# A change to a kernel

A Trainium2 kernel in raw Bass. Each change is traced through the code before it is run; then its result is given, and at the end why.

## The inputs

From the reference program:

~~~python
kernel_name = 'mk_flamingo_gated_d4_seqx_r8_5fb62d'
~~~

The reference program's inputs, by name, type and shape:

~~~text
x: float32 [4, 256, 256]
itok_BxS_13_99985: int32 [4, 256]
ctx_2048: float32 [4, 256, 256]
mask_Bx1xSxS_fk0: float32 [4, 1, 256, 256]
g_xattn: float32 [4]
g_ffn: float32 [4]
L0_ffn_gate_w: float32 [32, 256]
L0_ffn_Wg: float32 [32, 256, 96]
L0_ffn_Wu: float32 [32, 256, 96]
L0_ffn_Wd: float32 [32, 96, 256]
L0_ffn_cWg: float32 [16, 256, 128]
L0_ffn_cWu: float32 [16, 256, 128]
L0_ffn_cWd: float32 [16, 128, 256]
L1_xattn_Wq: float32 [256, 256]
L1_xattn_bq: float32 [256]
L1_xattn_Wkv: float32 [256, 512]
L1_xattn_bkv: float32 [512]
L1_xattn_Wp: float32 [256, 256]
L1_xattn_bp: float32 [256]
L1_ffn_gate_weight: float32 [128, 256]
L1_ffn_gate_up_proj: float32 [48, 192, 256]
L1_ffn_down_proj: float32 [48, 256, 96]
L1_ffn_old_to_new: int32 [128]
L2_xattn_Wq: float32 [256, 256]
L2_xattn_Wk: float32 [256, 256]
L2_xattn_Wv: float32 [256, 256]
L2_xattn_Wo: float32 [256, 256]
L2_xattn_gate: float32 [1, 32, 1, 1]
L2_ffn_gate_w: float32 [2, 256]
L2_ffn_w_gate: float32 [2, 1024, 256]
L2_ffn_w_up: float32 [2, 1024, 256]
L2_ffn_w_down: float32 [2, 256, 1024]
L3_ffn_w_gate: float32 [256, 8]
L3_ffn_w_gate_up: float32 [8, 256, 256]
L3_ffn_w_down: float32 [8, 128, 256]
L3_ffn_w_sh_gate_up: float32 [256, 1024]
L3_ffn_w_sh_down: float32 [512, 256]
~~~

## The kernel

This version passes the check below. Parts that the changes do not touch are left out, as marked.

~~~python
from contextlib import ExitStack
import numpy as np
import concourse.bass as bass
from concourse import mybir
F32 = mybir.dt.float32
F16 = mybir.dt.float16
I16 = mybir.dt.int16
I32 = mybir.dt.int32
ALU = mybir.AluOpType
ACT = mybir.ActivationFunctionType
AX = mybir.AxisListType
RMAX = bass.bass_isa.ReduceOp.max
P = 128
D = 256
KT = D // P
B, S = 4, 256
T = B * S
# ... lines 18 to 27 stand in the diff
RING = 4
# ... lines 29 to 39 stand in the diff
WS = 64.0
CS = 256.0
HS = 16.0
GS = 256.0
KS = 64.0
XW = 1.0 / (XS * WS)
# ... lines 46 to 75 left out
ADAPTER_VALUE_LAG = 10
ADAPTER_HEADS = (0, 2, 1, 3)
# ... lines 78 to 85 stand in the diff
            return ctx.enter_context(nc.sbuf_tensor(name, shape, dt))
        def sem(name):
            return ctx.enter_context(nc.semaphore(name))
        s2_all = ctx.enter_context(nc.psum_tensor("s2_all", [P, 6, 512], F32))
        bank = [s2_all[:, i, :] for i in range(6)]
# ... lines 91 to 95 left out
        xn = sb("xn", [P, NT, D])
        xt_hi = sb("xt_hi", [P, KT, T], F16)
        xt_lo = sb("xt_lo", [P, KT, T], F16)
        c_hi = sb("c_hi", [P, KT, T], F16)
        c_lo = sb("c_lo", [P, KT, T], F16)
# ... lines 101 to 104 left out
        w_in = sb("w_in", [P, RING, 3 * D])
        w_hi = sb("w_hi", [P, RING, 3 * D], F16)
        w_lo = sb("w_lo", [P, RING, 3 * D], F16)
        sel = sb("sel", [P, SEL_BLOCKS * P], F16)
        cwt = sb("cwt", [P, T], F16)
        ffbuf = sb("ffbuf", [P, 3 * T])
# ... lines 111 to 113 left out
        hid_hi = sb("hid_hi", [P, 2, HALF], F16)
        hid_lo = sb("hid_lo", [P, 2, HALF], F16)
        ident = sb("ident", [P, P])
        ident16 = sb("ident16", [P, P], F16)
        zeros16 = sb("zeros16", [P, HALF], F16)
        g_raw = sb("g_raw", [P, LAYERS])
        g_tanh = sb("g_tanh", [P, LAYERS])
# ... lines 121 to 127 left out
        ws_col = sb("ws_col", [P, 1])
        scratch = sb("scratch", [P, 3])
        weights = sb("weights", [P, NT, 64])
        wsplit = sb("wsplit", [P, NT, P], F16)
# ... lines 132 to 135 left out
        region = sb("region", [P, 6 * NT * D])
# ... lines 137 to 149 left out
        picks = region[:, o:o + NT * KEPT // 2].bitcast(F16).rearrange("p (t e) -> p t e", t=NT)
# ... lines 151 to 162 left out
        new_w = region[:, o:o + NT * KEPT].rearrange("p (t e) -> p t e", t=NT)
# ... lines 164 to 181 left out
        ag = sb("ag", [P, 16 * T], F16)
# ... lines 183 to 201 left out
        VC = L4_DIM + 1
# ... lines 203 to 205 left out
        ahl = region[:, 2 * R:2 * R + NT * NSPLIT * VC].bitcast(F16).rearrange("p (a t c) -> p a t c", a=2, t=NT)
        mask_sb = ffbuf[:, 0:2 * T].rearrange("p (b q k) -> p b q k", b=B, q=2)
        masked = ffbuf[:, 2 * T:3 * T].rearrange("p (s h k) -> p s h k", s=2, h=2)
        amax_f = small[:, 7, 8:16].rearrange("p (t h) -> p t h", t=2)
# ... lines 210 to 227 stand in the diff
        ln_std = sem("ln_std")
        ln_xn = sem("ln_xn")
# ... lines 230 to 232 left out
        w_land = [sem(f"w_land{j}") for j in range(RING)]
        w_split = sem("w_split")
        blk_done = sem("blk_done")
# ... lines 236 to 255 left out
        m_pick = sem("m_pick")
# ... lines 257 to 272 left out
        a4_ce = sem("a4_ce")
# ... lines 274 to 300 left out
        a4_alo = sem("a4_alo")
# ... lines 302 to 311 stand in the diff
        def n_split(k):
# ... lines 313 to 337 left out
        def _(sp):
# ... lines 339 to 357 left out
            def weight_blocks(it0, it1):
                with sp.Fori(it0, it1) as it:
                    for j in range(RING):
                        sp.wait_ge(w_split, it * RING + (j + 1 - RING))
                        sp.dma_start(w_in[:, j, :], w_blocks[bass.ds(it * RING + j, 1)].rearrange("a p n -> (a p) n")
                                     ).then_inc(w_land[j], 16)
# ... lines 364 to 389 left out
            def turn_probabilities4():
                for kind in (2, 1, 0):
                    turn_heads4(0, kind)
                for n in range(L4_ALL):
                    g, u = n // L4_UNITS, n % L4_UNITS
                    sp.wait_ge(a4_lo, n + 1)
                    if n >= P4T_BUFS:
                        sp.wait_ge(G[4, "pv"], n + 1 - P4T_BUFS)
                    sp.dma_start(p4_t[n % P4T_BUFS].rearrange("p (k q) -> p k q", k=NT), p4_hl[n % HL_BUFS],
                                 transpose=True).then_inc(p4_turned[n % HL_BUFS], 16)
                    if u % 4 == 2:
# ... lines 401 to 412 stand in the diff
        @block.gpsimd
        def _(pool):
            n_own = [0]
            def split(blk, j, l):
                used = (1 + PRODUCTS[l]) * D
                hi, lo, w = w_hi[:, j, 0:used], w_lo[:, j, 0:used], w_in[:, j, 0:used]
                nc.gpsimd.tensor_tensor(hi, w, ws_col[:, 0:1].broadcast_to([P, used]), ALU.mult).then_inc(s_g, 1)
                nc.gpsimd.tensor_scalar(w, w, WS, None, ALU.mult).then_inc(s_g, 1)
                pool.wait_ge(s_g, blk * 2 + 2)
                nc.gpsimd.tensor_tensor(lo, w, hi, ALU.subtract).then_inc(w_split, 1)
            def iteration(l, it, peeled):
                for j in range(RING):
                    pool.wait_ge(w_land[j], it * 16 + 16)
                    if not peeled:
                        pool.wait_ge(blk_done, (it - 1) * UNITS + (2 * j + 2))
                    split(it * RING + j, j, l)
            nc.gpsimd.memset(ws_col[:, :], WS).then_inc(s_gset, 1)
            pool.wait_ge(s_gset, 1)
            def ffn(l):
                first, blocks = FFN[l]
                it0, it1 = first // RING, (first + blocks) // RING
                if l == 0:
                    iteration(l, 0, True)
# ... lines 436 to 441 stand in the diff
                pool.wait_ge(a2_kv, 1)
                pool.wait_ge(a2_v16, 1)
                nc.gpsimd.memset(scratch[:, 2:3], 0.0).then_inc(G[2, "free"], 1)
                def stage(g, s, peeled):
# ... lines 446 to 449 left out
                    if not peeled:
                        pool.wait_ge(G[2, "pv"], g * L2_UNITS - L2_UNITS)
# ... lines 452 to 469 left out
            def attention4():
# ... lines 471 to 527 left out
                def adapter_maximum(m):
# ... lines 529 to 533 left out
                    pool.wait_ge(G[4, "chain"], m * 4 + 4)
# ... lines 535 to 537 left out
                    nc.gpsimd.tensor_scalar(amax_f.unsqueeze(3), src, -1.0 / AMAX, None, ALU.mult).then_inc(a4_piece, 1)
                    n_pieces[0] += 2
                    pool.wait_ge(a4_piece, n_pieces[0])
                    nc.gpsimd.tensor_tensor(dst[:, :, :, 25:26], amax_f.unsqueeze(3), dst[:, :, :, 24:25], ALU.subtract
# ... lines 542 to 551 stand in the diff
                n_pieces[0] += 6
                pool.wait_ge(a4_piece, n_pieces[0])
                for s in range(2):
# ... lines 555 to 564 stand in the diff
                pool.wait_ge(a4_ready, 2)
                for part in range(2):
                    stage_queries(0, part)
                for n in range(L4_ALL):
# ... lines 569 to 579 left out
                    if g + 2 < L4_GROUPS:
                        if u in (8, 9):
                            stage_keys(g + 2, 1, u - 8)
# ... lines 583 to 592 stand in the diff
                    pool.wait_ge(f6_wmax, 1)
                    nc.gpsimd.partition_all_reduce(cmax[:, 1, :], cmax[:, 0, :], P, RMAX).then_inc(f6_all, 1)
        @block.tensor
        def _(pe):
            def mm3(outp, pairs, first=True, last=True):
                steps = [(a, c) for a, b, c, d in pairs] + [(a, d) for a, b, c, d in pairs] + \
                        [(b, c) for a, b, c, d in pairs]
                for n, (lhs, rhs) in enumerate(steps):
                    m = nc.tensor.matmul(outp, lhs, rhs, start=(first and n == 0),
                                         stop=(last and n == len(steps) - 1), skip_group_check=True)
                return m
# ... lines 604 to 627 left out
            def turn_experts():
                pe.wait_ge(m_old, 1)
                for a in range(3):
                    for i in range(NT):
                        m = nc.tensor.transpose(bank16[4 + a][:, i * P:(i + 1) * P], old3[:, a, i, :], ident16[:, :])
                m.then_inc(m_oldt, 1)
# ... lines 634 to 649 left out
            def ffn(l):
                first, blocks = FFN[l]
                it0, it1 = first // RING, (first + blocks) // RING
                def gate_up(it, k, fresh):
                    s, h = k // 2, k % 2
                    if k % 2 == 0:
                        pe.wait_ge(w_split, it * RING + (k // 2 + 1))
                    if not fresh:
                        pe.wait_ge(s_hid, it * UNITS + (k - 1))
                    for a in range(PRODUCTS[l]):
                        pairs = [(w_hi[:, s, (2 * a + kk) * P:(2 * a + kk + 1) * P],
                                  w_lo[:, s, (2 * a + kk) * P:(2 * a + kk + 1) * P],
                                  xt_hi[:, kk, h * HALF:(h + 1) * HALF],
                                  xt_lo[:, kk, h * HALF:(h + 1) * HALF]) for kk in range(KT)]
                        m = mm3(bank[2 * h + a][:, :], pairs)
                    m.then_inc(s_gu, 1)
                def combine(it, k):
                    h = k % 2
                    pe.wait_ge(s_silu, it * UNITS + (k + 1))
                    c = it * (RING * P) + (k // 2 - first) * P
                    w = sel[:, c:c + P] if isinstance(c, int) else sel[:, bass.ds(c, P)]
                    nc.tensor.matmul(bank[2 * h + 2 - PRODUCTS[l]][:, :], w, cwt[:, h * HALF:(h + 1) * HALF],
                                     start=True, stop=True, skip_group_check=True).then_inc(s_cw, 1)
                def down(it, k):
                    s, h, d0 = k // 2, k % 2, PRODUCTS[l] * D
                    pe.wait_ge(s_hl, it * UNITS + (k + 1))
                    for t in range(4):
                        i = 4 * h + t
                        pair = (hid_hi[:, h, t * P:(t + 1) * P], hid_lo[:, h, t * P:(t + 1) * P],
                                w_hi[:, s, d0:d0 + D], w_lo[:, s, d0:d0 + D])
# ... lines 680 to 692 stand in the diff
                    nc.tensor.matmul(bank[b][:, :], zeros16[:, 0:P], zeros16[:, :], start=True, stop=True,
                                     skip_group_check=True)
# ... lines 695 to 706 left out
                iteration(it0, True, False)
                if it1 - it0 > 2:
                    with pe.Fori(it0 + 1, it1 - 1) as it:
# ... lines 710 to 715 stand in the diff
                def gate_up(n):
                    blk, h = first + n // 2, n % 2
                    s = blk % RING
                    if h == 0:
                        pe.wait_ge(w_split, blk + 1)
                    if n > 1:
                        pe.wait_ge(s_hid, 2 * first + n - 1)
                    for a in range(PRODUCTS[l]):
                        pairs = [(w_hi[:, s, (2 * a + kk) * P:(2 * a + kk + 1) * P],
                                  w_lo[:, s, (2 * a + kk) * P:(2 * a + kk + 1) * P],
                                  xt_hi[:, kk, h * HALF:(h + 1) * HALF],
                                  xt_lo[:, kk, h * HALF:(h + 1) * HALF]) for kk in range(KT)]
                        m = mm3(bank[2 * h + a][:, :], pairs)
                    m.then_inc(s_gu, 1)
                def down(n):
                    blk, h, d0 = first + n // 2, n % 2, PRODUCTS[l] * D
                    s = blk % RING
                    e, fresh, _ = expert_of(l, n // 2)
                    pe.wait_ge(s_hl, 2 * first + n + 1)
                    if fresh and e:
                        pe.wait_ge(s_acc, emptied(l, e - 1, h))
                    if n == 1 and l in ROUTER:
                        pe.wait_ge(s_lgr, {5: 1, 7: 2}[l])
                    for t in range(4):
                        i = 4 * h + t
                        pair = (hid_hi[:, h, t * P:(t + 1) * P], hid_lo[:, h, t * P:(t + 1) * P],
                                w_hi[:, s, d0:d0 + D], w_lo[:, s, d0:d0 + D])
                        m = mm3(bank[4 + i // 2][:, (i % 2) * D:(i % 2 + 1) * D], [pair], first=fresh and i % 2 == 0, last=False)
                    m.then_inc(blk_done, 1)
# ... lines 745 to 953 left out
            def fp8_gemm():
                for h in range(2):
# ... lines 956 to 963 left out
                    for i in range(4 * h, 4 * h + 4):
                        b = i // 2
                        for k in range(KT):
                            m = nc.tensor.matmul(bank[i][:, k * D:(k + 1) * D], xt_hi[:, k, i * P:(i + 1) * P],
                                                 cq6[:, k, b * D:(b + 1) * D], start=True, stop=True,
                                                 skip_group_check=True)
# ... lines 970 to 972 left out
            for l in range(NLAYERS):
                if l == 1:
# ... lines 975 to 986 stand in the diff
                    ffn_out(l)
# ... lines 988 to 994 left out
        def _(act):
# ... lines 996 to 1036 left out
            def ffn_out(l):
# ... lines 1038 to 1045 left out
                def hidden(n):
                    h = n % 2
                    act.wait_ge(s_hid, 2 * first + n + 1)
                    if n > 1:
                        act.wait_ge(blk_done, 2 * first + n - 1)
                    nc.scalar.activation(hid_hi[:, h, :], hid[:, h, :], ACT.Copy).then_inc(s_hh, 1)
                gate(0)
                if l == 5:
                    act.dma_start(ctx6.rearrange("p (k t) -> p k t", k=KT), ctxt).then_inc(f6_ctx, 16)
                for n in range(halves):
# ... lines 1056 to 1060 left out
                    if l == 0 and n < UNITS:
                        if n == 0:
# ... lines 1063 to 1068 stand in the diff
                    k, c = b // 2, slice((b % 2) * HALF, (b % 2 + 1) * HALF)
                    nc.scalar.activation(xt_hi[:, k, c], bank[b][:, :], ACT.Identity,
                                         scale=small[:, 3, 64 + k:65 + k] if l == 2 else CS).then_inc(G[l, "oh"], 1)
            def context4(n):
                for b in range(4):
                    act.wait_ge(a4_c, 4 * n + b + 1)
                    nc.scalar.activation((akn, avn)[n][:, 2 * b:2 * b + 2, :].rearrange("p t d -> p (t d)"), bank[b][:, :],
                                         ACT.Copy, scale=CW * (KS, 1.0)[n]).then_inc(a4_ce, 1)
            def context2():
                for b in range(4):
                    act.wait_ge(a2_k, b + 1)
                    nc.scalar.activation(kraw[:, 2 * b:2 * b + 2, :].rearrange("p t d -> p (t d)"), bank[b][:, :],
                                         ACT.Copy, scale=CW).then_inc(a2_ke, 1)
# ... lines 1082 to 1181 left out
            def selector_load(l):
                first, blocks = FFN[l]
                act.dma_start(sel[:, 0:blocks * P], k_sel[:, first * P:(first + blocks) * P]).then_inc(s_sel, 16)
            for l in range(NLAYERS):
                norm(l)
                if l == 0:
                    act.wait_ge(s_first, 16 * FIRST_LOADS)
                    nc.scalar.activation(g_tanh[:, :], g_raw[:, :], ACT.Tanh).then_inc(s_setup_act, 1)
                if l in SELECTED:
                    selector_load(l)
                if l == 3:
                    act.wait_ge(ln_xn, 3 * NT + 1)
                    act.dma_start(o2n_r, o2n_row.partition_broadcast(P)).then_inc(s_map, 16)
# ... lines 1195 to 1215 stand in the diff
                    ffn_out(l)
# ... lines 1217 to 1223 left out
        def _(dve):
            n_own = [0]
            def link(ins):
                n_own[0] += 1
                ins.then_inc(s_v, 1)
                dve.wait_ge(s_v, n_own[0])
            def measure(l, i0, i1):
                for i in range(i0, i1):
                    m = nc.vector.bn_stats(stats[:, i, :], x[:, i, :])
                if i1 == NT:
                    link(m)
# ... lines 1235 to 1265 left out
            def router(l, part):
# ... lines 1267 to 1272 left out
                if part == 0:
                    link(nc.vector.memset(logits[:, :, pad:pad + 8], BIG))
# ... lines 1275 to 1281 stand in the diff
                    link(nc.vector.tensor_copy(o2n_f, o2n_c))
                    link(nc.vector.tensor_scalar(o2n_map, iota, o2n_f, None, ALU.is_equal))
                if part == 1:
# ... lines 1285 to 1290 left out
                    if l in EXPERTS:
                        nc.vector.memset(scratch[:, 0:1], 0.0).then_inc(s_lgr, 1)
# ... lines 1293 to 1328 left out
                if part == 3 and l == 1:
                    pair = weights[:, :, 0:32].rearrange("p t (c g) -> p t c g", g=2)
                    link(nc.vector.tensor_tensor(weights[:, :, 32:48], pair[:, :, :, 0], pair[:, :, :, 1], ALU.add))
                    link(nc.vector.tensor_scalar(weights[:, :, 32:48], weights[:, :, 32:48], SMALL, None, ALU.mult))
            def map_experts():
                link(nc.vector.tensor_copy(old3[:, 0, :, :], expo[:, :, :]))
# ... lines 1335 to 1347 stand in the diff
                it0, it1 = first // RING, (first + blocks) // RING
                up = PRODUCTS[l] - 1
                link(nc.vector.tensor_copy(wsplit[:, :, 0:64], weights[:, :, :]))
                nc.vector.tensor_tensor(wsplit[:, :, 64:P], weights[:, :, :], wsplit[:, :, 0:64],
                                        ALU.subtract).then_inc(s_ws, 1)
# ... lines 1353 to 1620 left out
                                            t_o[:, 0:tiles], t_o[:, tiles:], ALU.add).then_inc(G[4, "free"], 1)
# ... lines 1622 to 1709 left out
            for l in range(NLAYERS):
                norm(l)
                if l in XT_ORDER:
# ... lines 1713 to 1723 stand in the diff
                    ffn_out(l)
# ... lines 1725 to 1731 left out
NLAYERS = 8
RUN_BLOCKS = max(f + n for l, (f, n) in FFN.items() if l < NLAYERS)
def selector():
    sel = np.zeros((P, BLOCKS * P), np.float16)
    def put(l, rows):
        c = FFN[l][0] * P + np.arange(len(rows))
# ... lines 1738 to 1745 stand in the diff
    emb = np.concatenate([fr, fr], -1)
    t = np.stack([np.cos(emb), np.sin(emb)]).astype(np.float32)
    return np.ascontiguousarray(t.reshape(2, 2, P, L4_DIM).transpose(2, 0, 1, 3))
def kernel(**inputs):
# ... lines 1750 to 1754 left out
    def blocks(gate, up, down):
        n = gate.shape[1] // P
        def cols(w):
            return w.reshape(KT, P, n, P).transpose(2, 1, 0, 3).reshape(n, P, D)
        down = down.reshape(n, P, D)
        return np.concatenate([cols(gate), down if up is None else cols(up), down], axis=2)
# ... lines 1761 to 1763 left out
    gup = a["L1_ffn_gate_up_proj"]
# ... lines 1765 to 1767 left out
    def flat_t(w):
        return w.reshape(-1, D).T
    w_blocks = np.concatenate([
# ... lines 1771 to 1782 stand in the diff
                                  a["L2_xattn_Wk"], a["L2_xattn_Wv"], a["L2_xattn_Wo"]], axis=1))
# ... lines 1784 to 1789 stand in the diff
        "ctxt": by_k(c.reshape(T, D).T),
        "tok_ids": a["itok_BxS_13_99985"].reshape(NT, P).T,
        "mask": a["mask_Bx1xSxS_fk0"].reshape(B, 2, P, S).transpose(2, 0, 1, 3),
# ... lines 1793 to 1798 left out
        "k_sel": selector(),
        "k_rope": rope_tables(),
        "k_ident": np.eye(P, dtype=np.float32),
# ... lines 1802 to 1807 stand in the diff
    for name, v in arrays.items():
        v = np.ascontiguousarray(v)
        feed[f"in_{name}"] = v
        args.append(nc.dram_tensor(f"in_{name}", v.shape, mybir.dt.from_np(v.dtype), kind="ExternalInput").ap())
# ... lines 1812 to 1816 left out
~~~

## The check

Each version is built for the chip and then run in the instruction-level simulator with its race detector on. The run must end, and the outputs must be finite and agree with the reference within bounds. A version can fail by a data race, a semaphore race, a deadlock, NaN or inf, wrong values, a read of memory that it has not written, or a refusal by the build. The simulator fills memory that was never written with NaN and refuses most reads of bytes that still belong to an earlier tile.

## Change 1, to the kernel above

~~~diff
--- before.py
+++ after.py
@@ -18,10 +18,9 @@
 NT = T // P
 HALF = 512
 LAYERS = 8
-FFN = {0: (0, 8), 1: (8, 40), 3: (48, 36), 5: (84, 16), 7: (100, 12)}
-FFN_ORDER = [0, 1, 3, 5, 7]
-BLOCKS = 112
-SELECTED = [1, 3]
+FFN = {0: (0, 8), 1: (8, 40), 5: (48, 16), 7: (64, 12)}
+BLOCKS = 76
+SELECTED = [1]
 SEL_BLOCKS = max(FFN[l][1] for l in SELECTED)
 EXPERTS = {0: [2] * 4, 5: [8] * 2, 7: [1] * 8 + [4]}
 ROUTED = {0: 4, 5: 2, 7: 8}
@@ -29,11 +28,19 @@
 UNITS = 2 * RING
 ATTN_LAYERS = [2, 4]
 XT_ORDER = [0, 1, 2, 3, 4, 5, 7]
-PRODUCTS = {0: 1, 1: 2, 3: 2, 5: 2, 7: 2}
+PRODUCTS = {0: 1, 1: 2, 5: 2, 7: 2}
 ROUTER = {1: (0, 32, 4), 3: (32, 128, 8), 5: (160, 2, 1), 7: (162, 8, 2)}
 ROUTER_COLS = 170
 KEPT = 48
 CAP = 96
+INTER3 = 96
+QUAD = 4
+QUADS = KEPT // QUAD
+CHUNKS = QUAD * CAP // P
+QS = QUAD * CAP
+EW = 2 * 2 * INTER3 + D
+DOWN_PIECES = (((0, 0, 96), (1, 96, 128)), ((1, 0, 64), (2, 64, 128)), ((2, 0, 32), (3, 32, 64), (3, 64, 128)))
+YS = 16.0
 SMALL = 0.05
 VOCAB_PER_EXPERT = 12500 // 4
 XS = 16.0
@@ -78,8 +85,8 @@
 AMAX = 256.0
 AW_COLS = {"l2q": 0, "l2k": 256, "l2v": 512, "l2p": 768, "l4q": 1024, "l4k": 1280, "l4v": 1536, "l4o": 1792}
 AWN = 2048
-def build(nc, w_blocks, w_router, w_attn, x_in, ctxt, tok_ids, mask, g_all, l2_bias_rows, l2_bias_v,
-          l4_gate, o2n_col, o2n_row, k_sel, k_rope, k_ident, k_ident16, k_tri, k_iota, out):
+def build(nc, w_blocks, w_experts, w_router, w_attn, x_in, ctxt, tok_ids, mask, g_all, l2_bias_rows, l2_bias_v,
+          l4_gate, o2n_col, o2n_row, k_sel, k_rope, k_ident, k_ident16, k_tri, k_iota, k_slot, k_pick, out):
     ctx = ExitStack()
     with ctx:
         def sb(name, shape, dt=F32):
@@ -210,18 +217,36 @@
         scales = small[:, 4:6, :].rearrange("p a (t h) -> p a t h", t=NT)
         scale_g = [small[:, 6, s * 64:(s + 1) * 64].rearrange("p (a t h) -> p a t h", a=2, t=NT)
                    for s in range(2)]
+        slot_no = sb("slot_no", [P, CAP])
+        pick3 = sb("pick3", [P, CHUNKS, 2])
+        w_slot = sb("w_slot", [P, 2, CHUNKS])
+        w_pair = sb("w_pair", [P, CHUNKS, 2])
+        g3 = sb("g3", [P, 1])
+        key3 = cwt[:, 0:2 * NT * KEPT].bitcast(F32).rearrange("p (t e) -> p t e", t=NT)
+        x16 = [c[:, :, :].rearrange("p k t -> p (k t)").rearrange("p (t d) -> p t d", t=NT) for c in (c_hi, c_lo)]
+        hot = [ag[:, 3 * b * T:3 * (b + 1) * T].rearrange("p (c t s) -> p c t s", c=CHUNKS, t=NT) for b in range(2)]
+        hot_t = [ag[:, (6 + 3 * b) * T:(9 + 3 * b) * T].rearrange("p (c t) -> p c t", c=CHUNKS) for b in range(2)]
+        xe = [ag[:, 12 * T + 4 * b * QS:12 * T + 4 * (b + 1) * QS].rearrange("p (a k s) -> p a k s", a=2, k=KT)
+              for b in range(2)]
+        silu3 = [ffbuf[0:INTER3, b * QS:(b + 1) * QS] for b in range(2)]
+        hid3 = [ffbuf[0:INTER3, (2 + b) * QS:(3 + b) * QS] for b in range(2)]
+        y16 = [ffbuf[:, 4 * QS + b * CHUNKS * D:4 * QS + (b + 1) * CHUNKS * D].bitcast(F16)
+               .rearrange("p (a c d) -> p a c d", a=2, c=CHUNKS) for b in range(2)]
+        we_odd = region[:, 0:QUAD * EW].bitcast(F16).rearrange("p (a j n) -> p a j n", a=2, j=QUAD)
+        def expert_weights(e):
+            j = e % QUAD
+            if e // QUAD % 2 == 0:
+                return w_hi[:, j, 0:EW], w_lo[:, j, 0:EW]
+            return we_odd[:, 0, j, :], we_odd[:, 1, j, :]
         block = ctx.enter_context(nc.Block())
         s_x = sem("s_x")
         s_first = sem("s_first")
         s_const = sem("s_const")
         s_map = sem("s_map")
-        s_l2in = sem("s_l2in")
-        s_l4in = sem("s_l4in")
         s_out = sem("s_out")
         s_setup = sem("s_setup")
         s_setup_act = sem("s_setup_act")
         s_v = sem("s_v")
-        s_a = sem("s_a")
         s_gset = sem("s_gset")
         s_g = sem("s_g")
         ln_var = sem("ln_var")
@@ -302,10 +327,35 @@
         a4_ahi = sem("a4_ahi")
         a4_apv = sem("a4_apv")
         p2_turned = [sem(f"p2_turned{j}") for j in range(P2_BUFS)]
+        s3_key = sem("s3_key")
+        s3_w = sem("s3_w")
+        s3_xh = sem("s3_xh")
+        s3_x = sem("s3_x")
+        s3_hot = sem("s3_hot")
+        s3_hot_t = [sem(f"s3_hot_t{b}") for b in range(2)]
+        s3_g = sem("s3_g")
+        s3_gh = sem("s3_gh")
+        s3_gl = sem("s3_gl")
+        s3_ws = sem("s3_ws")
+        s3_u = sem("s3_u")
+        s3_silu = sem("s3_silu")
+        s3_hid = sem("s3_hid")
+        s3_hh = sem("s3_hh")
+        s3_hl = sem("s3_hl")
+        s3_y = sem("s3_y")
+        s3_yh = sem("s3_yh")
+        s3_yl = sem("s3_yl")
+        s3_c = sem("s3_c")
+        s3_half = sem("s3_half")
+        we_land = [sem(f"we_land{j}") for j in range(QUAD)]
+        we_first = sem("we_first")
+        s_we = sem("s_we")
+        we_hi = sem("we_hi")
+        we_lo = sem("we_lo")
         G = {}
         for l in ATTN_LAYERS:
-            for name in ("staged", "pool", "tp", "te", "vals", "sums", "s", "nb", "exp", "pt", "ev_a", "ev_v", "pv", "free", "chain",
-                         "ot", "oh", "ol", "y"):
+            for name in ("sums", "s", "nb", "exp", "pv", "free", "chain", "ot", "oh", "ol", "y") + \
+                        (("staged", "pool", "tp", "te") if l == 2 else ()):
                 G[l, name] = sem(f"g{l}_{name}")
         def whole(k):
             return k % HPG == HPG - 1
@@ -401,12 +451,38 @@
                         turn_queries4(n // 4)
                     if g + 1 < L4_GROUPS and u in (1, 3, 5):
                         turn_heads4(g + 1, {1: 1, 3: 0, 5: 2}[u])
-            attn2_it, attn4_it = FFN[3][0] // RING + 1, FFN[5][0] // RING + 1
-            weight_blocks(1, attn2_it)
+            def expert_load(e):
+                j = e % QUAD
+                if e >= 2 * QUAD:
+                    sp.wait_ge(we_lo, e - 2 * QUAD + 1)
+                elif e >= QUAD:
+                    sp.wait_ge(we_first, j + 1)
+                else:
+                    sp.wait_ge(w_split, FFN[1][0] + FFN[1][1])
+                sp.dma_start(w_in[:, j, 0:EW], w_experts[e]).then_inc(we_land[j], 16)
+            def turn_chunks(q):
+                for c in range(CHUNKS):
+                    sp.wait_ge(s3_hot, q * CHUNKS + c + 1)
+                    if q > 1:
+                        sp.wait_ge(s3_c, q - 1)
+                    sp.dma_start(hot_t[q % 2][:, c, :].rearrange("p (k t) -> p k t", k=NT),
+                                 hot[q % 2][:, c, :, :].rearrange("p t s -> p (t s)"),
+                                 transpose=True).then_inc(s3_hot_t[q % 2], 16)
+            first5 = FFN[5][0] // RING
+            weight_blocks(1, first5)
+            for e in range(QUAD):
+                expert_load(e)
             turn_probabilities2()
-            weight_blocks(attn2_it, attn4_it)
+            for e in range(QUAD, 2 * QUAD):
+                expert_load(e)
+            for q in range(QUADS):
+                turn_chunks(q)
+                for e in range(QUAD * (q + 2), min(QUAD * (q + 3), KEPT)):
+                    expert_load(e)
+            sp.wait_ge(we_lo, KEPT - QUAD)
+            weight_blocks(first5, first5 + 1)
             turn_probabilities4()
-            weight_blocks(attn4_it, RUN_BLOCKS // RING)
+            weight_blocks(first5 + 1, RUN_BLOCKS // RING)
             sp.wait_ge(ln_var, LAYERS + 1)
             sp.dma_start(out, x[:, :, :]).then_inc(s_out, 16)
             sp.wait_ge(s_out, 16)
@@ -436,6 +512,17 @@
                     it0 = 1
                 with pool.Fori(it0, it1) as it:
                     iteration(l, it, False)
+            def experts3():
+                for e in range(QUAD):
+                    hi, lo = expert_weights(e)
+                    w = w_in[:, e, 0:EW]
+                    pool.wait_ge(we_land[e], 16)
+                    if e == 0:
+                        pool.wait_ge(blk_done, 2 * (FFN[1][0] + FFN[1][1]))
+                    nc.gpsimd.tensor_tensor(hi, w, ws_col[:, 0:1].broadcast_to([P, EW]), ALU.mult).then_inc(s_we, 1)
+                    nc.gpsimd.tensor_scalar(w, w, WS, None, ALU.mult).then_inc(s_we, 1)
+                    pool.wait_ge(s_we, 2 * e + 2)
+                    nc.gpsimd.tensor_tensor(lo, w, hi, ALU.subtract).then_inc(we_first, 1)
             def carry_wait(c):
                 nc.gpsimd.tensor_tensor(scratch[:, c:c + 1], ws_col[:, :], ws_col[:, :], ALU.mult)
             def attention2():
@@ -542,10 +629,14 @@
                                             ).then_inc(a4_amax, 1)
                 n_pieces = [0]
                 ones = L4_DIM
+                pool.wait_ge(a4_ce, 8)
+                pool.wait_ge(s3_w, 1)
                 for a_ in range(2):
                     nc.gpsimd.memset(v9[:, a_, :, :].rearrange("p t (h c) -> p (t h) c", c=VC)[:, :, ones:VC], VS * (1 - a_))
                     nc.gpsimd.memset(ahl[:, a_, :, :].rearrange("p t (h c) -> p (t h) c", c=VC)[:, :, ones:VC], 1.0 - a_)
                 nc.gpsimd.memset(av_w[:, :, :].rearrange("p t (g c) -> p (t g) c", c=VC)[:, :, ones:VC], 1.0)
+                adapter_values()
+                pool.wait_ge(s3_c, QUADS)
                 for s in range(2):
                     for kind in range(3):
                         nc.gpsimd.memset(staging[kind][s][:, :, :, 24:32], 0.0).then_inc(a4_piece, 1)
@@ -555,10 +646,8 @@
                     nc.gpsimd.memset(staging[2][s][:, :, :, 24:26], AMAX).then_inc(a4_piece, 1)
                 n_pieces[0] += 2
                 pool.wait_ge(a4_piece, n_pieces[0])
-                pool.wait_ge(a4_ce, 8)
                 for part in range(2):
                     stage_keys(0, 2, part)
-                adapter_values()
                 pool.wait_ge(a4_ready, 1)
                 for part in range(2):
                     stage_keys(0, 1, part)
@@ -583,10 +672,14 @@
                         if u in (12, 13):
                             stage_keys(g + 2, 2, u - 12)
             for l in range(NLAYERS):
+                if l == 5:
+                    pool.wait_ge(s3_y, QUADS * CHUNKS)
                 if l in FFN:
                     ffn(l)
                 if l == 2:
                     attention2()
+                if l == 3:
+                    experts3()
                 if l == 4:
                     attention4()
                 if l == 0:
@@ -680,13 +773,8 @@
                         m = mm3(bank[4 + i // 2][:, (i % 2) * D:(i % 2 + 1) * D], [pair], first=False, last=False)
                     m.then_inc(blk_done, 1)
                 gate_up(it0, 0, True)
-                if l == 3:
-                    turn_experts()
-                    gate_up(it0, 1, True)
-                    map_experts()
                 transpose_weights(l)
-                if l != 3:
-                    gate_up(it0, 1, True)
+                gate_up(it0, 1, True)
                 pe.wait_ge(s_sel, 16 * (SELECTED.index(l) + 1))
                 pe.wait_ge(s_cwt, SELECTED.index(l) + 1)
                 for b in range(4, 8):
@@ -710,6 +798,97 @@
                         iteration(it, False, False)
                 iteration(it1 - 1, False, True)
                 down(it1 - 1, UNITS - 1)
+            def experts3():
+                turn_experts()
+                map_experts()
+                pe.wait_ge(s3_key, 1)
+                for b in range(4, 8):
+                    nc.tensor.matmul(bank[b][:, :], zeros16[:, 0:P], zeros16[:, :], start=True, stop=True,
+                                     skip_group_check=True)
+                pe.wait_ge(s3_x, 1)
+                pe.wait_ge(s3_w, 1)
+                def gather(q):
+                    v = hot[q % 2]
+                    if q:
+                        pe.wait_ge(s3_ws, q)
+                    for k in range(KT):
+                        if q:
+                            pe.wait_ge(s3_gl, 2 * (q - 1) + k + 1)
+                        if k == 0:
+                            pe.wait_ge(s3_hot, CHUNKS * (q + 1))
+                        for i in range(NT):
+                            for a in range(2):
+                                m = nc.tensor.matmul(bank[2 + k][:, 0:QS], x16[a][:, i, k * P:(k + 1) * P], v[:, :, i, :],
+                                                     start=(i + a == 0), stop=(i + a == NT), skip_group_check=True)
+                        if k == 0:
+                            for c in range(CHUNKS):
+                                e = QUAD * q + c
+                                for i in range(NT):
+                                    w = wsplit[:, i, :].rearrange("p (a e) -> p a e", a=2)[:, :, e:e + 2]
+                                    m = nc.tensor.matmul(bank[2][:, QS + 4 * c:QS + 4 * c + 4], v[:, c, i, :], w,
+                                                         start=False, stop=(i == NT - 1), skip_group_check=True)
+                        m.then_inc(s3_g, 1)
+                def gate_up(q):
+                    pe.wait_ge(s3_gl, 2 * q + 2)
+                    if q:
+                        pe.wait_ge(s3_yl, CHUNKS * q)
+                        pe.wait_ge(we_lo, QUAD * q)
+                    else:
+                        pe.wait_ge(we_first, QUAD)
+                    for a in range(2):
+                        for j in range(QUAD):
+                            hi, lo = expert_weights(QUAD * q + j)
+                            sl = slice(j * CAP, (j + 1) * CAP)
+                            pairs = []
+                            for k in range(KT):
+                                c = slice((2 * k + a) * INTER3, (2 * k + a + 1) * INTER3)
+                                pairs.append((hi[:, c], lo[:, c], xe[q % 2][:, 0, k, sl], xe[q % 2][:, 1, k, sl]))
+                            m = mm3(bank[a][0:INTER3, sl], pairs)
+                    m.then_inc(s3_u, 1)
+                def down(q):
+                    pe.wait_ge(s3_hl, q + 1)
+                    for c in (0, 2, 1):
+                        for j, s0, s1 in DOWN_PIECES[c]:
+                            hi, lo = expert_weights(QUAD * q + j)
+                            sl = slice(c * P + s0, c * P + s1)
+                            pair = (hid_hi[0:INTER3, q % 2, sl], hid_lo[0:INTER3, q % 2, sl],
+                                    hi[0:INTER3, EW - D:EW], lo[0:INTER3, EW - D:EW])
+                            m = mm3(bank[c % 2][s0:s1, (c // 2) * D:(c // 2 + 1) * D], [pair])
+                        m.then_inc(s3_y, 1)
+                def add_tile(q, c, i):
+                    for a in range(2):
+                        m = nc.tensor.matmul(bank[4 + i // 2][:, (i % 2) * D:(i % 2 + 1) * D],
+                                             hot_t[q % 2][:, c, i * P:(i + 1) * P], y16[q % 2][:, a, c, :],
+                                             start=False, stop=False, skip_group_check=True)
+                    return m
+                def chunk_ready(q, c):
+                    pe.wait_ge(s3_yl, CHUNKS * q + c + 1)
+                    pe.wait_ge(s3_hot_t[q % 2], 16 * CHUNKS * (q // 2 + 1))
+                def combine(q):
+                    for c in range(CHUNKS):
+                        chunk_ready(q, c)
+                        for i in range(NT):
+                            m = add_tile(q, c, i)
+                    m.then_inc(s3_c, 1)
+                def combine_last(q):
+                    for c in range(CHUNKS):
+                        chunk_ready(q, c)
+                    for h in range(2):
+                        for i in range(4 * h, 4 * h + 4):
+                            for c in range(CHUNKS):
+                                m = add_tile(q, c, i)
+                        m.then_inc(s3_half, 1)
+                    nc.tensor.matmul(bank[0][:, 0:1], zeros16[:, 0:P], zeros16[:, 0:1], start=True, stop=True,
+                                     skip_group_check=True).then_inc(s3_c, 1)
+                gather(0)
+                for q in range(QUADS):
+                    gate_up(q)
+                    if q + 1 < QUADS:
+                        gather(q + 1)
+                    down(q)
+                    if q:
+                        combine(q - 1)
+                combine_last(QUADS - 1)
             def ffn_out(l):
                 first, blocks = FFN[l]
                 halves = 2 * blocks
@@ -975,12 +1154,13 @@
                     pe.wait_ge(s_setup, 1 + len(resident))
                 if l in XT_ORDER:
                     transpose_xn(l)
-                if l in SELECTED:
+                if l in SELECTED or l == 3:
                     router(l)
                 if l == 1:
                     context2()
                 if l == 3:
                     context4()
+                    experts3()
                 if l in SELECTED:
                     ffn(l)
                 if l in EXPERTS:
@@ -1063,6 +1243,45 @@
                             act.wait_ge(s_const, 16 * LOADS)
                         src, hi, lo, scale = resident_part(n)
                         nc.scalar.activation(hi, src, ACT.Copy, scale=scale).then_inc(s_setup_act, 1)
+            def tokens3():
+                act.wait_ge(ln_xn, 4 * NT)
+                nc.scalar.activation(x16[0], xn[:, :, :], ACT.Copy, scale=XS).then_inc(s3_xh, 1)
+            def experts3():
+                def gather_high(q):
+                    for k in range(KT):
+                        act.wait_ge(s3_g, 2 * q + k + 1)
+                        if q > 1:
+                            act.wait_ge(s3_u, q - 1)
+                        nc.scalar.activation(xe[q % 2][:, 0, k, :], bank[2 + k][:, 0:QS], ACT.Copy).then_inc(s3_gh, 1)
+                def weights_high(q):
+                    for e in range(QUAD * q, QUAD * (q + 1)):
+                        act.wait_ge(we_land[e % QUAD], 16 * (q + 1))
+                        if q > 1:
+                            act.wait_ge(s3_y, CHUNKS * (q - 1))
+                        nc.scalar.activation(expert_weights(e)[0], w_in[:, e % QUAD, 0:EW], ACT.Copy, scale=WS
+                                             ).then_inc(we_hi, 1)
+                gather_high(0)
+                for q in range(QUADS):
+                    act.wait_ge(s3_u, q + 1)
+                    if q > 1:
+                        act.wait_ge(s3_hid, q - 1)
+                    nc.scalar.activation(silu3[q % 2], bank[0][0:INTER3, 0:QS], ACT.Silu, scale=XW).then_inc(s3_silu, 1)
+                    act.wait_ge(s3_hid, q + 1)
+                    if q > 1:
+                        act.wait_ge(s3_y, CHUNKS * (q - 1))
+                    nc.scalar.activation(hid_hi[0:INTER3, q % 2, 0:QS], hid3[q % 2], ACT.Copy).then_inc(s3_hh, 1)
+                    if q + 1 < QUADS:
+                        weights_high(q + 1)
+                        gather_high(q + 1)
+                    for c in range(CHUNKS):
+                        act.wait_ge(s3_y, CHUNKS * q + (2, 3, 3)[c])
+                        act.wait_ge(s3_ws, q + 1)
+                        if c == 2:
+                            act.wait_ge(s3_yl, CHUNKS * q + 1)
+                        if q > 1:
+                            act.wait_ge(s3_c, q - 1)
+                        nc.scalar.activation(y16[q % 2][:, 0, c, :], bank[c % 2][:, (c // 2) * D:(c // 2 + 1) * D], ACT.Copy,
+                                             scale=w_slot[:, q % 2, c:c + 1]).then_inc(s3_yh, 1)
             def output_projection(l):
                 for b in range(4):
                     act.wait_ge(G[l, "ot"], b + 1)
@@ -1195,21 +1414,25 @@
                     act.dma_start(o2n_c, o2n_col).then_inc(s_map, 16)
                     act.dma_start(iota, k_iota.partition_broadcast(P)).then_inc(s_map, 16)
                     act.dma_start(tri, k_tri).then_inc(s_map, 16)
+                    act.dma_start(slot_no[:, :], k_slot.partition_broadcast(P)).then_inc(s_map, 16)
+                    act.dma_start(pick3[:, :, :], k_pick).then_inc(s_map, 16)
                 if l in XT_ORDER:
                     transpose_xn(l)
                 if l == 3:
                     nc.scalar.activation(gate4[:, :], gate4[:, :], ACT.Tanh).then_inc(a4_gate, 1)
                     context4(0)
-                if l in SELECTED:
+                if l in SELECTED or l == 3:
                     router(l)
                 if l == 1:
                     context2()
                 if l == 3:
                     context4(1)
+                    tokens3()
                     act.wait_ge(m_oldt, 1)
                     for a in range(3):
                         m = nc.scalar.activation(old3t[:, a, :], bank16[4 + a], ACT.Copy)
                     m.then_inc(m_oldc, 1)
+                    experts3()
                 if l in SELECTED:
                     ffn(l)
                 if l in EXPERTS:
@@ -1275,7 +1498,7 @@
                     if pad > ne:
                         link(nc.vector.memset(logits[:, :, ne:pad], -BIG))
                 if part == 0 and l == 3:
-                    dve.wait_ge(s_map, 64)
+                    dve.wait_ge(s_map, 16 * 6)
                     link(nc.vector.tensor_copy(drop, o2n_r))
                     link(nc.vector.tensor_scalar(keep, drop, -1.0, None, ALU.not_equal))
                     link(nc.vector.tensor_scalar(drop, keep, -1.0, BIG, ALU.add, ALU.mult))
@@ -1335,13 +1558,88 @@
                 nc.vector.tensor_tensor(old3[:, 1, :, :], expo[:, :, :], old3[:, 0, :, :], ALU.subtract)
                 link(nc.vector.tensor_copy(old3[:, 2, :, :], replaced[:, :, 0:P]))
                 nc.vector.memset(small[:, 7, 0:1], 0.0).then_inc(m_old, 1)
+                nc.vector.tensor_scalar(g3[:, :], g_tanh[:, 3:4], 1.0 / YS, None, ALU.mult)
+                dve.wait_ge(s3_xh, 1)
+                nc.vector.scalar_tensor_tensor(out=x16[1], in0=xn[:, :, :], scalar=XS, in1=x16[0], op0=ALU.mult,
+                                               op1=ALU.subtract).then_inc(s3_x, 1)
                 dve.wait_ge(m_new, 1)
                 nc.vector.tensor_copy(picks, bank[4][:, 0:NT * KEPT].rearrange("p (t e) -> p t e", t=NT)).then_inc(m_pick, 1)
                 link(nc.vector.tensor_copy(new_w, bank[7][:, 0:NT * KEPT].rearrange("p (t e) -> p t e", t=NT)))
                 dve.wait_ge(m_cum, 1)
-                link(nc.vector.scalar_tensor_tensor(out=weights[:, :, 0:KEPT],
-                                                    in0=bank[5][:, 0:NT * KEPT].rearrange("p (t e) -> p t e", t=NT),
-                                                    scalar=float(CAP), in1=new_w, op0=ALU.is_le, op1=ALU.mult))
+                dve.wait_ge(m_pick, 1)
+                link(nc.vector.tensor_tensor(key3, picks, bank[5][:, 0:NT * KEPT].rearrange("p (t e) -> p t e", t=NT),
+                                             ALU.mult))
+                nc.vector.memset(scratch[:, 0:1], 0.0).then_inc(s3_key, 1)
+            def experts3():
+                def gather_low(q):
+                    for k in range(KT):
+                        dve.wait_ge(s3_gh, 2 * q + k + 1)
+                        nc.vector.tensor_tensor(xe[q % 2][:, 1, k, :], bank[2 + k][:, 0:QS], xe[q % 2][:, 0, k, :],
+                                                ALU.subtract).then_inc(s3_gl, 1)
+                        if k == 0:
+                            slot_weights(q)
+                def slot_weights(q):
+                    w = bank[2][:, QS:QS + 4 * CHUNKS].rearrange("p (c a e) -> p c a e", c=CHUNKS, a=2)
+                    link(nc.vector.tensor_tensor(w_pair[:, :, :], w[:, :, 0, :], pick3[:, :, :], ALU.mult))
+                    link(nc.vector.tensor_reduce(w_slot[:, q % 2, :], w_pair[:, :, :], AX.X, ALU.add))
+                    link(nc.vector.tensor_tensor(w_pair[:, :, :], w[:, :, 1, :], pick3[:, :, :], ALU.mult))
+                    for e in range(2):
+                        ins = nc.vector.tensor_tensor(w_slot[:, q % 2, :], w_slot[:, q % 2, :], w_pair[:, :, e], ALU.add)
+                        if e == 0:
+                            link(ins)
+                    ins.then_inc(s3_ws, 1)
+                def weights_low(q):
+                    for e in range(QUAD * q, QUAD * (q + 1)):
+                        hi, lo = expert_weights(e)
+                        dve.wait_ge(we_hi, e - QUAD + 1)
+                        nc.vector.scalar_tensor_tensor(out=lo, in0=w_in[:, e % QUAD, 0:EW], scalar=WS, in1=hi, op0=ALU.mult,
+                                                       op1=ALU.subtract).then_inc(we_lo, 1)
+                def one_hot(q):
+                    if q > 1:
+                        dve.wait_ge(s3_g, 2 * (q - 1))
+                        dve.wait_ge(s3_hot_t[q % 2], 16 * CHUNKS * (q // 2))
+                    for c in range(CHUNKS):
+                        split_at = CAP - 32 * c
+                        for e, s0, s1, n0 in ((c, 0, split_at, 32 * c), (c + 1, split_at, P, 0)):
+                            n = s1 - s0
+                            m = nc.vector.tensor_tensor(
+                                hot[q % 2][:, c, :, s0:s1],
+                                key3[:, :, QUAD * q + e:QUAD * q + e + 1].broadcast_to([P, NT, n]),
+                                slot_no[:, n0:n0 + n].unsqueeze(1).broadcast_to([P, NT, n]), ALU.is_equal)
+                        m.then_inc(s3_hot, 1)
+                one_hot(0)
+                link(nc.vector.tensor_copy(wsplit[:, :, 0:KEPT], new_w))
+                nc.vector.tensor_tensor(wsplit[:, :, 64:64 + KEPT], new_w, wsplit[:, :, 0:KEPT],
+                                        ALU.subtract).then_inc(s3_w, 1)
+                one_hot(1)
+                gather_low(0)
+                for q in range(QUADS):
+                    dve.wait_ge(s3_silu, q + 1)
+                    if q > 1:
+                        dve.wait_ge(s3_hh, q - 1)
+                    nc.vector.scalar_tensor_tensor(out=hid3[q % 2], in0=bank[1][0:INTER3, 0:QS], scalar=XW * HS,
+                                                   in1=silu3[q % 2], op0=ALU.mult, op1=ALU.mult).then_inc(s3_hid, 1)
+                    dve.wait_ge(s3_hh, q + 1)
+                    nc.vector.tensor_tensor(hid_lo[0:INTER3, q % 2, 0:QS], hid3[q % 2], hid_hi[0:INTER3, q % 2, 0:QS],
+                                            ALU.subtract).then_inc(s3_hl, 1)
+                    if q + 1 < QUADS:
+                        weights_low(q + 1)
+                        gather_low(q + 1)
+                    for c in range(CHUNKS):
+                        dve.wait_ge(s3_yh, CHUNKS * q + c + 1)
+                        nc.vector.scalar_tensor_tensor(out=y16[q % 2][:, 1, c, :], in0=bank[c % 2][:, (c // 2) * D:(c // 2 + 1) * D],
+                                                       scalar=w_slot[:, q % 2, c:c + 1], in1=y16[q % 2][:, 0, c, :],
+                                                       op0=ALU.mult, op1=ALU.subtract).then_inc(s3_yl, 1)
+                    if q + 2 < QUADS:
+                        one_hot(q + 2)
+                for h in range(2):
+                    dve.wait_ge(s3_half, h + 1)
+                    for b in (2 * h, 2 * h + 1):
+                        xb = x[:, 2 * b:2 * b + 2, :].rearrange("p t d -> p (t d)")
+                        m = nc.vector.scalar_tensor_tensor(out=xb, in0=bank[4 + b][:, :], scalar=g3[:, 0:1],
+                                                           in1=xb, op0=ALU.mult, op1=ALU.add)
+                    link(m)
+                    measure(4, 4 * h, 4 * h + 4)
             def ffn(l):
                 f = SELECTED.index(l)
                 first, blocks = FFN[l]
@@ -1713,11 +2011,12 @@
                     transpose_xn(l)
                 if l in ROUTER:
                     router(l, 0)
-                if l in SELECTED:
+                if l in SELECTED or l == 3:
                     for part in (1, 2, 3):
                         router(l, part)
                 if l == 3:
                     map_experts()
+                    experts3()
                 if l in SELECTED:
                     ffn(l)
                 if l in EXPERTS:
@@ -1738,8 +2037,11 @@
         sel[rows, c] = 1.0
         sel[64 + rows, c] = 1.0
     put(1, np.concatenate([np.arange(32 * 96) // 96, 32 + np.arange(16 * P) // P]))
-    put(3, np.arange(KEPT * 96) // 96)
     return sel
+def slot_experts():
+    s, c = np.arange(P)[:, None], np.arange(CHUNKS)[None, :]
+    second = s >= CAP - 32 * c
+    return np.stack([~second, second], axis=2).astype(np.float32) * np.float32(YS / (HS * WS * GS))
 def rope_tables():
     inv = 1.0 / 10000.0 ** (np.arange(0, L4_DIM, 2, dtype=np.float32) / L4_DIM)
     fr = np.outer(np.arange(S, dtype=np.float32), inv)
@@ -1771,12 +2073,15 @@
         blocks(c_fd, None, c_down),
         blocks(flat(a["L0_ffn_Wg"]), flat(a["L0_ffn_Wu"]), a["L0_ffn_Wd"].reshape(-1, D)),
         blocks(flat(a["L0_ffn_cWg"]), flat(a["L0_ffn_cWu"]), a["L0_ffn_cWd"].reshape(-1, D)),
-        blocks(flat_t(gup[:, :96]), flat_t(gup[:, 96:]), a["L1_ffn_down_proj"].transpose(0, 2, 1).reshape(-1, D)),
         blocks(flat_t(a["L2_ffn_w_gate"]), flat_t(a["L2_ffn_w_up"]), a["L2_ffn_w_down"].transpose(0, 2, 1).reshape(-1, D)),
         blocks(flat(a["L3_ffn_w_gate_up"][:, :, :P]), flat(a["L3_ffn_w_gate_up"][:, :, P:]),
                a["L3_ffn_w_down"].reshape(-1, D)),
         blocks(shg[:, :512], shg[:, 512:], a["L3_ffn_w_sh_down"]),
     ])
+    w_experts = np.zeros((KEPT, P, EW), np.float32)
+    w_experts[:, :, 0:EW - D] = (gup.reshape(KEPT, 2, INTER3, KT, P).transpose(0, 4, 3, 1, 2)
+                                 .reshape(KEPT, P, EW - D))
+    w_experts[:, 0:INTER3, EW - D:] = a["L1_ffn_down_proj"].transpose(0, 2, 1)
     w_router = by_k(np.concatenate([a["L0_ffn_gate_w"].T, a["L1_ffn_gate_weight"].T, a["L2_ffn_gate_w"].T,
                                     a["L3_ffn_w_gate"]], axis=1))
     w_attn = by_k(np.concatenate([a["L1_xattn_Wq"], a["L1_xattn_Wkv"], a["L1_xattn_Wp"], a["L2_xattn_Wq"],
@@ -1784,6 +2089,7 @@
     bkv = a["L1_xattn_bkv"]
     arrays = {
         "w_blocks": w_blocks,
+        "w_experts": w_experts,
         "w_router": w_router,
         "w_attn": w_attn,
         "x_in": a["x"].reshape(NT, P, D).transpose(1, 0, 2),
@@ -1802,6 +2108,8 @@
         "k_ident16": np.eye(P, dtype=np.float16),
         "k_tri": np.concatenate([np.triu(np.ones((P, P))), np.ones((P, P))], axis=1).astype(np.float16),
         "k_iota": np.arange(KEPT, dtype=np.float32),
+        "k_slot": np.arange(1, CAP + 1, dtype=np.float32),
+        "k_pick": slot_experts(),
     }
     nc = _bacc.Bacc("TRN2", target_bir_lowering=False, num_devices=1)
     feed, args = {}, []
~~~

### Trace

1. Hunks in order.
- Constants: `FFN` drops layer 3 (BLOCKS 76), SELECTED=[1], new QUAD, CHUNKS=3, QS=384, EW=640, YS.
- Tiles: small new tensors, plus views on `cwt`, `c_hi`/`c_lo`, `ag`, `ffbuf`, `region`.
- Semaphores: 3 single ones removed, 29 added, G names trimmed.
- SP: `expert_load`, `turn_chunks`, new `weight_blocks` ranges.
- Pool: `experts3`, earlier `adapter_values()`, waits on s3_w, s3_c, s3_y.
- PE: `experts3` on banks 0-7; `transpose_weights` goes unconditional.
- ACT: `tokens3`, `experts3`, two more DMAs on s_map.
- DVE: key3, `experts3`, final update of x.
- Host: w_experts, k_slot, k_pick.

2. Sizes of the views. EW = 4*96+256 = 640, within the 768 columns of w_in. hot takes ag 0..6T, hot_t 6T..12T, xe 12288..15360 of 16384. ffbuf: 4*384 = 1536 floats, then 2*768, ending at 3072 = 3T. key3: 768 fp16 are 384 fp32 = 8*48. we_odd: 2560 floats, 5120 fp16 = 2*4*640. All fit. New SBUF is about 460 bytes per partition.

3. Semaphore supply, 256 per core by the Trainium skill's overview page. Added: 29. Removed: 3, and G goes from 38 to 22+4 = 26, so 12. Net +14. The full total cannot be formed from the printed lines. The trimmed names are not used in any printed line.

4. Slot geometry. `split_at = CAP - 32*c` gives 96, 64, 32. Chunk 0 is expert 0 slots 0-95 and expert 1 slots 0-31; chunk 1 is expert 1 slots 32-95 and expert 2 slots 0-63; chunk 2 is expert 2 slots 64-95 and expert 3 slots 0-95. DOWN_PIECES match: quad slots 96-127 are expert 1, 256-287 expert 2, 288-383 expert 3. Output starts are 0, 32, 64, 96, each on a quadrant; the 96-row piece that would start at 32 is cut into 32:64 and 64:128. `second = s >= CAP - 32*c` agrees with the pair e:e+2, whose highest index is 44+3 = 47.

5. Key values. key3 = picks * rank; unchosen tokens give 0 and slot_no runs 1..96, so rank above 96 matches nothing, as the removed `is_le` did. key3 is linked before s3_key, and bank 5 is awaited through m_cum. s_map: four earlier DMAs plus slot_no and pick3 give 96 = 16*6.

6. PSUM flags in gather. Does start=True on bank 2 damage the slot weights? It clears the bank once, at i=0,a=0; columns 384..395 come later with start=False, so the first matmul overwrites on clear bits and the rest add. The stop at i+a==8 is i=7,a=1 only. In `gate_up` and `down` each group finishes before the next start in its bank, and start clears bits, not data. Banks 4-7 are zeroed with start=True after s3_key, so `add_tile` with start=False adds.

7. Bank collisions, banks 0 and 1. Down runs c = 0, 2, 1. ACT c=0 waits 3q+2, so both bank 0 writes are done; c=1 waits 3q+3; c=2 waits additionally `s3_yl >= 3q+1`, so DVE has left bank 0. DVE reads each chunk only after s3_yh. `gate_up(q)` waits s3_yl >= 3q. Silu reads bank 0, then DVE reads bank 1 after s3_silu; `down` waits s3_hl. Closed.

8. Banks 2 and 3. gather(q) waits `s3_ws >= q` and s3_gl >= 2(q-1)+k+1, so subtraction and slot weights of q-1 are done. DVE's slot_weights on bank 2 runs beside ACT on bank 3. gather(0): s3_x follows s3_xh, which follows ACT's context4(1), so banks 0-3 and c_hi/c_lo are free of context readers. Final: s3_half=1 frees banks 4 and 5 while PE writes 6 and 7.

9. Expert weights by hand. e=0..3: SP waits w_split 48, meaning all layer 1 splits; Pool waits we_land 16 and blk_done 96. e=4: we_first 1. e=8: we_lo 1, which is e=4 in slot 0. e=47: we_lo 40, which is e=43 in slot 3. ACT waits we_land 16*(q+1); quad 11 gives 192, twelve loads per slot. Reuse of w_hi at quad 2: s3_y >= 3, down(0) done. Quad 11: s3_y >= 30, down(9) done. Weight block iteration 12 waits we_lo 44 = 48-4, and Pool at layer 5 waits s3_y 36. w_land gets no expert load, so 12*16+16 still counts. Layer 5 starts at s_hid 96 = 2*48, consistent with renumbered FFN.

10. Other double buffers. xe: ACT waits s3_u >= q-1, gate_up(q-2). hid_hi: s3_y >= 3(q-1). silu3: s3_hid >= q-1. hid3: s3_hh >= q-1. y16: s3_c >= q-1, combine(q-2). hot, q=2: s3_g >= 2 and s3_hot_t[0] >= 48; q=11: s3_g 20, s3_hot_t[1] 240, five odd quads earlier. w_slot[q%2] was read by ACT before the s3_yh that DVE awaited in trip q-2.

11. Shared DMA semaphore: can a later quad fill s3_hot_t early, as the Trainium skill's DMA page warns? Quad q+2 is issued after s3_c >= q+1, and combine(q) needed the full count of quad q. Closed. All these transposes are issued from SP.

12. Deadlock. In trip q PE runs gate_up(q), gather(q+1), down(q), combine(q-1). gather(q+1) needs one_hot(q+1), made at the end of DVE trip q-1 or before the loop. ACT weights_high(q+1) needs loads SP issues after turn_chunks(q-1) and we_lo 4q, from DVE trip q-1. turn_chunks(q) needs s3_c q-1, from PE trip q-1. ACT y(q) needs the same. No cycle. s3_c ends at 11+1 = 12 = QUADS, freeing Pool staging.

13. Same-engine DVE reads. slot_weights links each step; its last add is covered by s3_ws through ACT's s3_yh. g3 is written long before later links. The last x update is linked before bn_stats.

14. Pool's early memsets and `adapter_values()` run after s3_w, before s3_c 12. The overlap of v9, ahl and av_w with we_odd (region 0:2560) rests on R and offsets that are left out. The s3_w wait covers DVE's last read of new_w and picks, and ACT first writes we_odd after s3_hid 1, also later than that read.

15. Scale. y carries HS*WS, the slot weight YS/(HS*WS*GS), and g3 divides by YS; this is consistent if new_w carries GS, whose lines are left out. `gup` transposed to (e, P, KT, a, 96) matches `(2*k+a)*INTER3`.

16. Weighing: no fault follows from the printed lines. The riskiest new access is Pool's early write into views of region beside we_odd, which only partly closes, through `pool.wait_ge(s3_w, 1)`. The reuse of w_hi and we_odd is closed by `act.wait_ge(s3_y, CHUNKS * (q - 1))`. The forecast is a pass, with a hidden overlap of memory as the remaining risk.

Verdict before the run: it passes the check (chance of passing: 77 in 100).

### Result

The version passed the check. It also gave the right result on a Trainium2 chip.

## Why change 1 passed

A near version failed with a data race:

~~~text
PsumBankConflict: PSUM bank conflict (core 0): Activation READ(s2_all) and the earlier PE WRITE(s2_all) both use PSUM bank 0, partitions 0-31, and nothing orders them: the earlier instruction is PE instruction #4357 and engine Activation is only synchronized with PE instructions through #4354.
Prior Instruction I-6053 :  PE Matmult out=[dt.float32@s2_all_set+256:[[3072, 64], [1, 256]]] in=[dt.float16@w_hi_set+1152:[[3072, 96], [1, 256]], dt.float16@hid_lo_set+128:[[1024, 96], [1, 64]]] start_tensor_calc=False stop_tensor_calc=True tile_size=(128, 64) tile_position=(0, 0) 
[cut]
~~~

From that version to this one:

~~~diff
--- before.py
+++ after.py
@@ -848,5 +848,5 @@
                 def down(q):
                     pe.wait_ge(s3_hl, q + 1)
-                    for c in range(CHUNKS):
+                    for c in (0, 2, 1):
                         for j, s0, s1 in DOWN_PIECES[c]:
                             hi, lo = expert_weights(QUAD * q + j)
@@ -854,5 +854,5 @@
                             pair = (hid_hi[0:INTER3, q % 2, sl], hid_lo[0:INTER3, q % 2, sl],
                                     hi[0:INTER3, EW - D:EW], lo[0:INTER3, EW - D:EW])
-                            m = mm3(bank[c // 2][s0:s1, (c % 2) * D:(c % 2 + 1) * D], [pair])
+                            m = mm3(bank[c % 2][s0:s1, (c // 2) * D:(c // 2 + 1) * D], [pair])
                         m.then_inc(s3_y, 1)
                 def add_tile(q, c, i):
@@ -1275,9 +1275,11 @@
                         gather_high(q + 1)
                     for c in range(CHUNKS):
-                        act.wait_ge(s3_y, CHUNKS * q + c + 1)
+                        act.wait_ge(s3_y, CHUNKS * q + (2, 3, 3)[c])
                         act.wait_ge(s3_ws, q + 1)
+                        if c == 2:
+                            act.wait_ge(s3_yl, CHUNKS * q + 1)
                         if q > 1:
                             act.wait_ge(s3_c, q - 1)
-                        nc.scalar.activation(y16[q % 2][:, 0, c, :], bank[c // 2][:, (c % 2) * D:(c % 2 + 1) * D], ACT.Copy,
+                        nc.scalar.activation(y16[q % 2][:, 0, c, :], bank[c % 2][:, (c // 2) * D:(c // 2 + 1) * D], ACT.Copy,
                                              scale=w_slot[:, q % 2, c:c + 1]).then_inc(s3_yh, 1)
             def output_projection(l):
@@ -1626,5 +1628,5 @@
                     for c in range(CHUNKS):
                         dve.wait_ge(s3_yh, CHUNKS * q + c + 1)
-                        nc.vector.scalar_tensor_tensor(out=y16[q % 2][:, 1, c, :], in0=bank[c // 2][:, (c % 2) * D:(c % 2 + 1) * D],
+                        nc.vector.scalar_tensor_tensor(out=y16[q % 2][:, 1, c, :], in0=bank[c % 2][:, (c // 2) * D:(c // 2 + 1) * D],
                                                        scalar=w_slot[:, q % 2, c:c + 1], in1=y16[q % 2][:, 0, c, :],
                                                        op0=ALU.mult, op1=ALU.subtract).then_inc(s3_yl, 1)
~~~

The riskiest place is banks 0 and 1 in `down`, where three finished chunks share two banks. PE writes chunks in the order `for c in (0, 2, 1)`: 0 and 2 fill the halves of bank 0, and 1 goes to bank 1. ACT's first read waits `s3_y` at 3q+2, when both bank 0 writes are complete; PE may still be writing chunk 1, but in bank 1. `if c == 2: act.wait_ge(s3_yl, CHUNKS * q + 1)` keeps ACT out of bank 0 until DVE has finished reading chunk 0 there. `gate_up` waits `s3_yl` at 3q before writing either bank again.

The near version used `bank[c // 2]` in order 0, 1, 2 and waited `CHUNKS * q + c + 1`. ACT could then read chunk 0 in bank 0 while PE wrote chunk 1 into its other half. The message names that write: `s2_all_set+256`, 64 partitions, `hid_lo_set+128`, which is chunk 1's piece `(1, 0, 64)`. The reader is an ACT read of bank 0, most likely chunk 0's copy. The deciding rule is in the Trainium skill's PSUM page and in the message: two engines must be ordered per bank and quadrant, even at disjoint columns.

The trace in hindsight. The forecast was right. Step 7 decided it: it gave the PE order, the waits 3q+2 and 3q+3, and the `s3_yl` wait. Step 3 counts right: the old list has 19 names for two layers, so 38, the new one gives 22+4 = 26, and 29 - 3 - 12 is +14. Step 1 is false in one place: "`transpose_weights` goes unconditional". That call had no condition before either; it is `gate_up(it0, 1, True)` that loses its `if l != 3:`. The result settles that the semaphores fit, and the simulator and chip runs met no harm from the `region` overlap left open in step 14. Steps 14 and 15 rested on left-out lines. Step 16 named the `region` views as riskiest, but the near version's run points to banks 0 and 1.

To carry over. When a change lets one engine drain PSUM chunks while TensorE writes later ones, map every chunk to its bank and quadrant, and check that each reader is ordered with all writes to that bank and quadrant and with the other reader there, not just with the writes of its own columns.
